# A change to a kernel

A Trainium2 kernel in raw Bass. Each change is traced through the code before it is run; then its result is given, and at the end why.

## The inputs

From the reference program:

~~~python
kernel_name = 'mk_xattn_ffn_d4_seqx_r8_3784f4'
~~~

The reference program's inputs, by name, type and shape:

~~~text
x: float32 [8, 256, 128]
ctx_1024: float32 [8, 512, 128]
fside_BxS2_0: float32 [8, 512]
mask_Bx1xSxS2_ik0: int32 [8, 1, 256, 512]
mask_BxS2_bf1: bool [8, 512]
L0_ffn_router_w: float32 [16, 128]
L0_ffn_router_b: float32 [16]
L0_ffn_w1: float32 [512, 128]
L0_ffn_b1: float32 [512]
L0_ffn_w2: float32 [128, 512]
L0_ffn_b2: float32 [128]
L1_xattn_Wv: float32 [128, 128]
L1_xattn_Wk: float32 [128, 128]
L1_xattn_Wq: float32 [128, 128]
L1_xattn_Wo: float32 [128, 128]
L1_xattn_bo: float32 [128]
L1_ffn_norm1_w: float32 [128]
L1_ffn_w1: float32 [512, 128]
L1_ffn_act_scale: float32 [1]
L1_ffn_act_bias: float32 [1]
L1_ffn_norm2_w: float32 [512]
L1_ffn_w2: float32 [128, 512]
L2_xattn_Wq: float32 [1024, 128]
L2_xattn_Wkv: float32 [2048, 128]
L2_xattn_Wout: float32 [128, 1024]
L2_xattn_b_out: float32 [128]
L2_ffn_wqkv: float32 [2, 128, 1536]
L2_ffn_q_scale: float32 [2, 64]
L2_ffn_k_scale: float32 [2, 64]
L2_ffn_wo: float32 [2, 512, 128]
L2_ffn_ln_g: float32 [2, 128]
L2_ffn_ln_b: float32 [2, 128]
L2_ffn_w1: float32 [2, 128, 682]
L2_ffn_b1: float32 [2, 682]
L2_ffn_w2: float32 [2, 341, 128]
L2_ffn_b2: float32 [2, 128]
L3_xattn_wq: float32 [128, 128]
L3_xattn_bq: float32 [128]
L3_xattn_wk: float32 [128, 128]
L3_xattn_bk: float32 [128]
L3_xattn_wv: float32 [128, 128]
L3_xattn_bv: float32 [128]
L3_xattn_wo: float32 [128, 128]
L3_xattn_bo: float32 [128]
L3_ffn_clip_x: float32 [1]
L3_ffn_clip_down: float32 [1]
L3_ffn_w_gate: float32 [352, 128]
L3_ffn_w_up: float32 [352, 128]
L3_ffn_w_down: float32 [128, 352]
~~~

## The kernel

This version passes the check below. Parts that the changes do not touch are left out, as marked.

~~~python
import numpy as np
import concourse.bass as bass
from concourse import mybir
from contextlib import ExitStack
F32 = mybir.dt.float32
BF16 = mybir.dt.bfloat16
I32 = mybir.dt.int32
U8 = mybir.dt.uint8
ACT = mybir.ActivationFunctionType
ALU = mybir.AluOpType
AX = mybir.AxisListType
P = 128
# ... lines 13 to 28 left out
        self.before = 0
# ... lines 30 to 178 left out
def load_constants(m, ctx):
# ... lines 180 to 207 left out
    for s in m.signals:
        s.before += {m.loaded: 32, m.tables_loaded: 0}.get(s, 2)
# ... lines 210 to 215 left out
class Norm:
# ... lines 217 to 252 left out
    def close(self, steps):
        m, t = self.m, self.tiles
        for s, n in ((m.row_stats, t), (m.row_moments, t), (m.var_eps, 2), (m.row_rstd, 2), (m.normed, t)):
            s.before += n * steps
# ... lines 257 to 386 left out
def l0_block_ffn(m):
# ... lines 388 to 392 left out
    NB, TOP, HC = 16, 4, 4
    LOW, CHOSEN = -3.0e38, 3.0e38
    T, BT = B * S, 512
    STEPS, TS = T // BT, BT // P
    with ExitStack() as ctx:
# ... lines 398 to 412 left out
        SPREAD = CHOICE + 2
# ... lines 414 to 649 left out
def pair_attention(m, tag, wq, wk, wv, wo, bo, bq=None, bk=None, bv=None, mask=None, mask_t=None, key_bias=None, follow=None):
# ... lines 651 to 663 left out
    XT, Q, K, V, MX, OT, ONT, OUT = range(8)
    jobs = []
    for b in range(B):
        if b == 0:
            jobs += [(-100, XT, 0, 0), (-99, Q, 0, 0)]
        elif b == 1:
            jobs += [(-14, XT, 1, 0), (-12, Q, 1, 0)]
        else:
            jobs += [(16 * b - 35, K, b, 0), (16 * b - 34, XT, b, 0), (16 * b - 32, Q, b, 0)]
        jobs += [(16 * b - 1, V, b, 0), (16 * b - 5, MX, b, 0), (16 * b + 2, MX, b, 1), (16 * b + 20, OT, b, 0),
                 (16 * b + 22, OT, b, 1), (16 * b + 24, ONT, b, 0), (16 * b + 25, OUT, b, 0)]
    jobs.sort()
    number = {j[1:]: n for n, j in enumerate(jobs)}
    filled_at = {h: job for h, *job in jobs}
# ... lines 678 to 680 left out
    with ExitStack() as ctx:
# ... lines 682 to 737 left out
        with nc.Block() as block:
# ... lines 739 to 831 left out
            def _(pool):
# ... lines 833 to 849 left out
                def split_keys(b):
                    pool.wait_ge(*is_drained(K, b, 0))
# ... lines 852 to 857 left out
                def split_queries(b):
                    pool.wait_ge(*is_drained(Q, b, 0))
# ... lines 860 to 907 left out
            def _(dve):
# ... lines 909 to 916 left out
                def scale(b):
                    dve.wait_ge(*m.row_rstd.after(min(b, 2) + 1))
                    if b >= 2:
                        dve.wait_ge(*is_filled(XT, b - 2, 0))
# ... lines 921 to 944 left out
                def add_output(b):
                    dve.wait_ge(*is_filled(OUT, b, 0))
# ... lines 947 to 955 left out
                dve.wait_ge(*is_drained(Q, 0, 0))
# ... lines 957 to 962 left out
                for t in range(-LEAD, LAST_SLOT + 1):
                    for j in range(2):
# ... lines 965 to 967 left out
                        job, b, n = filled_at.get(2 * t + j - 1, (None, 0, 0))
                        if job == OT:
                            normalise(b, n)
                        if job == OUT:
# ... lines 972 to 974 left out
                        if follow is not None:
                            at, offset = divmod(2 * t + j - FOLLOWED, 16)
                            if offset == 0 and 0 <= at < B - 1:
                                dve.wait_ge(*is_drained(OUT, at, 0))
                            if 0 <= at < B - 1:
                                follow.vector(dve, at, offset)
                dve.wait_ge(*m.misc_drained.after(len(jobs)))
# ... lines 982 to 986 left out
            def _(act):
# ... lines 988 to 999 left out
                def drain(job, b, half):
                    act.wait_ge(*is_filled(job, b, half))
                    drained = m.misc_drained.sem
                    if job == XT:
                        act.activation(xnT[b % 2][:], misc[:, 0:S], ACT.Copy).then_inc(drained, 1)
                    if job == Q:
                        if b >= 1:
                            act.wait_ge(*m.q_split.after(b))
                        if bq is None:
                            act.activation(q_all[:], misc[:, 0:S], ACT.Copy, scale=SC).then_inc(drained, 1)
                        else:
                            act.wait_ge(*m.ready_made.after(1))
                            act.activation(q_all[:], misc[:, 0:S], ACT.Identity, bias=bq_s[:, 0:1], scale=SC).then_inc(drained, 1)
                    if job == K:
                        if b >= 2:
                            act.wait_ge(*(m.k_split.after(b - 2) if b > 2 else first.all_split))
                        if bk is None:
                            act.activation(k_all, misc[:], ACT.Copy).then_inc(drained, 1)
                        else:
                            act.activation(k_all, misc[:], ACT.Identity, bias=bk_s[:, 0:1]).then_inc(drained, 1)
                    if job == V:
                        if b >= NV:
                            act.wait_ge(*m.pv_done.after(4 * (b - NV + 1)))
                        else:
                            act.wait_ge(*m.zeroed.after(2 * NV))
                        act.activation(v[b % NV][:].rearrange("p c (h w) -> p (c h) w", w=32)[:, :, 0:HD],
                                       misc[:].rearrange("p (n e) -> p n e", e=HD), ACT.Copy).then_inc(drained, 1)
                    if job == MX:
                        n = 2 * b + half
                        if n >= 2:
                            act.wait_ge(*landed(m.max_moved, n - 2, 32))
                        act.activation(mT[n % 2][:], misc[0:24, 0:S], ACT.Copy).then_inc(drained, 1)
                    if job == ONT:
                        act.activation(onT[:], misc[:, 0:S], ACT.Copy).then_inc(drained, 1)
                drain(XT, 0, 0)
                drain(Q, 0, 0)
# ... lines 1036 to 1040 left out
                for t in range(-LEAD, LAST_SLOT + 1):
                    for j in range(2):
# ... lines 1043 to 1047 left out
                        job, b, half = filled_at.get(2 * t + j - 1, (None, 0, 0))
                        if job not in (None, OT, OUT):
                            drain(job, b, half)
            @block.tensor
            def _(pe):
                def fill(job, b, half):
# ... lines 1054 to 1056 left out
                    if (job, b) == (XT, 1):
                        pe.wait_ge(*m.bo_spread.after(1))
                    if job == XT:
# ... lines 1060 to 1062 left out
                    if job == Q:
                        if b == 0:
                            pe.wait_ge(*m.qk_loaded.after(NQK))
                        pe.wait_ge(*is_drained(XT, b, 0))
                        ins = pe.matmul(misc[:, 0:S], wq_s[:], xnT[b % 2][:], start=True, stop=True)
                    if job == K:
                        pe.wait_ge(*ctx_landed(b))
                        ins = pe.matmul(misc[:], wk_s[:], ctx_of(b), start=True, stop=True)
                    if job == V:
# ... lines 1072 to 1086 left out
                    if job == OUT:
# ... lines 1088 to 1125 left out
                def outputs(group, c):
                    b, g = divmod(group, 4)
                    pe.wait_ge(*m.exp_done.after(2 * (2 * group + 1) + c // 2 + 1))
                    if c == 0:
                        if group:
                            pe.wait_ge(*m.pv_copied.after(group))
                        if g == 0:
                            pe.wait_ge(*is_drained(V, b, 0))
# ... lines 1134 to 1138 left out
                fill(XT, 0, 0)
                fill(Q, 0, 0)
                pe.wait_ge(*m.loaded.after(NLOAD))
                pe.wait_ge(*is_drained(Q, 0, 0))
# ... lines 1143 to 1161 left out
        for s, n in ((m.loaded, NLOAD), (m.qk_loaded, NQK), (m.row_stats, NT), (m.row_moments, NT), (m.var_eps, 3), (m.row_rstd, 3),
# ... lines 1163 to 1168 left out
                     (m.misc_filled, len(jobs)), (m.misc_drained, len(jobs)),
# ... lines 1170 to 1313 left out
class FirstLocal:
    SHIFT, TURN, QK, V = 0, 1, 2, 2 + 2 * TPB
    JOBS = V + TPB
# ... lines 1317 to 1343 left out
    def fill(self, pe, n, out, empty):
# ... lines 1345 to 1353 left out
                ins = pe.transpose(out[:, t * P:(t + 1) * P], self.hb[:, t, :], k["ident"])
            return ins
        if n == self.QK:
            pe.wait_ge(*m.local_loaded.after(48))
            pe.wait_ge(*empty(self.TURN))
        j, w = divmod(n - self.QK, 2) if n < self.V else (n - self.V, 2)
        return pe.matmul(out[:], self.hT[:, j * P:(j + 1) * P], self.wqkv[:, w * 512:(w + 1) * 512], start=True, stop=True)
    def drain(self, act, n, bank):
        if n == self.SHIFT:
            return act.activation(self.hb[:, :, D // 2:D], bank[:, 0:2 * TPB * D // 2].rearrange("p (t e) -> p t e", e=D // 2), ACT.Copy)
        if n == self.TURN:
            return act.activation(self.hT[:], bank[:], ACT.Copy)
        if n < self.V:
            j, w = divmod(n - self.QK, 2)
            return act.activation(self.qk[:, j, w].rearrange("p h e -> p (h e)"), bank[:], ACT.Copy)
        return act.activation(self.v[:, n - self.V, :], bank[:], ACT.Copy)
    def square(self, act, j, empty):
        for w in range(2):
            act.wait_ge(*empty(self.QK + 2 * j + w))
        act.activation(self.sq[j], self.qk[:, j].rearrange("p w h e -> p (w h e)"), ACT.Square).then_inc(self.m.local_squared.sem, 1)
    def power(self, pool, j):
        m, cols = self.m, slice(j * 2 * self.NH, (j + 1) * 2 * self.NH)
        pool.wait_ge(*m.local_squares_ready.after(j + 1))
        pool.tensor_tensor(self.rn[:, cols], self.ssc[:, cols], m.consts["minus_half"][:, 0:2 * self.NH], ALU.pow).then_inc(m.local_powers.sem, 1)
    def tables(self, dve):
        m, k, HD = self.m, self.m.consts, self.HD
        dve.wait_ge(*m.local_loaded.after(48))
        for w, (a, bb) in enumerate((("rot_qa", "rot_qb"), ("rot_ka", "rot_kb"))):
            sc = lambda lo, n: self.scales[:, w, lo:lo + n].unsqueeze(1).to_broadcast([P, TPB, n])
            fa = k[a].rearrange("p (t e) -> p t e", e=HD)
            fb = k[bb].rearrange("p (t e) -> p t e", e=HD)
            dve.tensor_tensor(self.ta[:, w], fa, sc(0, HD), ALU.mult).then_inc(m.local_tables.sem, 1)
            dve.tensor_tensor(self.tb[:, w, :, 0:32], fb[:, :, 0:32], sc(32, 32), ALU.mult).then_inc(m.local_tables.sem, 1)
            dve.tensor_tensor(self.tb[:, w, :, 32:64], fb[:, :, 32:64], sc(0, 32), ALU.mult).then_inc(m.local_tables.sem, 1)
    def copy_half(self, dve):
        dve.tensor_copy(self.hb[:, :, 0:D // 2], self.y[:, 0:2 * TPB, 0:D // 2]).then_inc(self.m.local_unshifted.sem, 1)
    def sum_squares(self, dve, j):
        m, NH = self.m, self.NH
        dve.wait_ge(*m.local_squared.after(j + 1))
        dve.tensor_reduce(self.ss[:, j, :], self.sq[j].rearrange("p (h e) -> p h e", e=self.HD), AX.X, ALU.add).then_inc(m.local_summed.sem, 1)
        dve.wait_ge(*m.local_summed.after(j + 1))
        dve.tensor_scalar(self.ssc[:, j * 2 * NH:(j + 1) * 2 * NH], self.ss[:, j, :], 1e-24, None, ALU.max).then_inc(m.local_squares_ready.sem, 1)
    def rotate(self, dve, j, empty):
        m, NH, HD = self.m, self.NH, self.HD
        dve.wait_ge(*m.local_tables.after(6))
        dve.wait_ge(*empty(self.QK + 2 * j + 1))
        dve.tensor_tensor(self.own[:, j], self.qk[:, j], self.ta[:, :, j, :].unsqueeze(2).to_broadcast([P, 2, NH, HD]), ALU.mult)\
            .then_inc(m.local_rotated.sem, 1)
        for w in range(2):
            for hf in range(2):
                to, of = slice(32 * hf, 32 * hf + 32), slice(32 - 32 * hf, 64 - 32 * hf)
                dve.tensor_tensor(self.other[j][:, w, :, to], self.qk[:, j, w, :, of], self.tb[:, w, j, to].unsqueeze(1).to_broadcast([P, NH, 32]),
                                  ALU.mult).then_inc(m.local_rotated.sem, 1)
    def normalise(self, dve, j):
        m, NH = self.m, self.NH
        flat = lambda t: t.rearrange("p w h e -> p (w h e)")
        dve.wait_ge(*m.local_rotated.after(5 * (j + 1)))
        dve.tensor_tensor(flat(self.own[:, j]), flat(self.own[:, j]), flat(self.other[j]), ALU.add).then_inc(m.local_added.sem, 1)
        dve.wait_ge(*m.local_added.after(j + 1))
        dve.wait_ge(*m.local_powers.after(j + 1))
        heads = self.own[:, j].rearrange("p w h e -> p (w h) e")
        dve.tensor_tensor(heads, heads, self.rn[:, j * 2 * NH:(j + 1) * 2 * NH].unsqueeze(2).to_broadcast([P, 2 * NH, self.HD]),
                          ALU.mult).then_inc(m.local_normed.sem, 1)
    def close(self):
        m = self.m
        for s, n in ((m.local_loaded, 48), (m.local_tables, 6), (m.local_unshifted, 1), (m.local_squared, TPB), (m.local_summed, TPB),
                     (m.local_squares_ready, TPB), (m.local_rotated, 5 * TPB), (m.local_added, TPB), (m.local_powers, TPB), (m.local_normed, TPB)):
            s.before += n
def wide_attention(m):
    nc, d, x, k = m.nc, m.dram, m.x, m.consts
    first = m.first_pairs
    local = m.local = FirstLocal(m, first)
    y = local.y
    hd, NG = 64, HEADS // 2
    ROUNDS = 2
    NC = NG // ROUNDS
    QB, KB = S // BLK, KV // BLK
    STEPS = ROUNDS * QB
    UNITS = 2 * STEPS
    RING = 2
# ... lines 1434 to 1451 stand in the diff
        return jobs
    before = [(XT, 0, 0), (Q, 0, 0), (Q, 0, 1)]
    steps = {(b, s): step_jobs(b, s) for b in range(B) for s in range(STEPS)}
    behind = [(LOCAL, B - 1, 6), (LOCAL, B - 1, 7), (OUT, B - 1, 0), (OUT, B - 1, 1)]
    jobs = before + [job for b in range(B) for s in range(STEPS) for job in steps[b, s]] + behind
    number = {job: n for n, job in enumerate(jobs)}
    with ExitStack() as ctx:
        sb = lambda name, shape, dt=F32: sbuf(m, ctx, f"{name}_l2x", shape, dt)
        st, mv = sb("st", [P, NT, 6]), sb("mv", [P, NT, 2])
        ve, rs = sb("ve", [P, NT]), sb("rs", [P, NT])
        out_st, out_mv = sb("out_st", [P, NT, 6]), sb("out_mv", [P, NT, 2])
        out_ve, out_rs = sb("out_ve", [P, NT]), sb("out_rs", [P, NT])
        xn = [sb(f"xn{u}", [P, TPB, D]) for u in range(2)]
        xnT = [sb(f"xnT{u}", [P, S]) for u in range(2)]
        wq, wk = first.wq, first.wk
        wo = sb("wo", [P, NG, D])
        bo = sb("bo", [P, D])
        key_u8 = sb("key_u8", [P, B * KV], U8)
        ctxT = [first.ctxT, sb("ctxT1", [P, KV])]
        q, kT, v = sb("q", [P, NG, S]), first.kT, first.values
        mask_b = [sb(f"mask_b{u}", [P, KV], BF16) for u in range(2)]
        nmax = sb("nmax", [P, 2, UNITS])
        sums = sb("sums", [P, ROUNDS, 2, QB])
        inv = sb("inv", [P, 2 * QB])
        spread = [sb(f"spread{r}", [P, 2 * QB, BLK]) for r in range(ROUNDS)]
        probs = [sb(f"probs{n}", [P, KV]) for n in range(4)]
        pT = [sb(f"pT{r}", [P, 2, KB, S]) for r in range(ROUNDS)]
        o = sb("o", [P, NG, S])
        scratch = [sb("scratch", [P, 2 * 512])[:], wq[:]]
        local.works_in(scratch, scratch)
        ring = [psum(m, ctx, f"ring{n}_l2x", [P, 512]) for n in range(RING)]
        s_ps = [psum(m, ctx, f"s_ps{n}_l2x", [P, KV]) for n in range(2)]
        pv_ps = psum(m, ctx, "pv_ps_l2x", [P, NC, 512])
        bank = lambda job: ring[number[job] % RING]
        fills = lambda job: m.filled[number[job] % RING].sem
        drains = lambda job: m.drained[number[job] % RING].sem
        free = lambda job: m.drained[number[job] % RING].after(number[job] // RING)
        full = lambda job: m.filled[number[job] % RING].after(number[job] // RING + 1)
        empty = lambda job: m.drained[number[job] % RING].after(number[job] // RING + 1)
        empty_local = lambda n: empty((LOCAL, B - 1, n))
        last_two = lambda of: sorted((job for job in of if job in number), key=lambda job: number[job])[-RING:]
        half = lambda f, b, r, n: [(f, b, i) for i in range(n * r // ROUNDS, n * (r + 1) // ROUNDS)]
        of_scores = lambda b, r: last_two(half(K, b, r, NG) + half(Q, b, r, NQ))
        of_values = lambda b, r: last_two(half(V, b, r, NV))
        def ahead(b, s):
            return (b, s + 1) if s + 1 < STEPS else (b + 1, 0)
        with nc.Block() as block:
            @block.sync
            def _(sp):
                def load_ctx(b):
                    sp.dma_start(ctxT[b % 2][:], d["ctxT"][:, b * KV:(b + 1) * KV]).then_inc(m.streamed[b % 2].sem, 16)
                sp.dma_start(key_u8[:], d["key_mask"][0].partition_broadcast(P)).then_inc(m.mask_landed[0].sem, 16)
                load_ctx(1)
                sp.dma_start(bo[:], d["L2_xattn_b_out"][0].partition_broadcast(P)).then_inc(m.bias_loaded.sem, 16)
                sp.dma_start(wo[:], d["L2_xattn_Wout"].rearrange("(g p) n -> p g n", p=P)).then_inc(m.loaded.sem, 16)
                for b in range(2, B):
                    if b > 2:
                        sp.wait_ge(*full((V, b - 2, NV - 1)))
                    load_ctx(b)
                local.load(sp, 0)
            @block.gpsimd
            def _(pool):
                def power(t0, t1, n):
                    pool.wait_ge(*m.var_eps.after(n))
                    pool.tensor_tensor(rs[:, t0:t1], ve[:, t0:t1], k["minus_half"][:, 0:t1 - t0], ALU.pow).then_inc(m.row_rstd.sem, 1)
                def add_bias(b):
                    pool.wait_ge(*m.normed.after(TPB * (b + 1)))
                    rows = x[:, TPB * b:TPB * (b + 1), :]
                    pool.tensor_tensor(rows, rows, bo[:].unsqueeze(1).to_broadcast([P, TPB, D]), ALU.add).then_inc(m.bias_added.sem, 1)
                def spread_inv(n):
                    pool.wait_ge(*m.sums_inverted.after(n + 1))
                    if n >= ROUNDS:
                        pool.wait_ge(*m.pv_done.after(n - 1))
                    pool.tensor_tensor(spread[n % ROUNDS][:], inv[:].unsqueeze(2).to_broadcast([P, 2 * QB, BLK]),
                                       k["eye32"].unsqueeze(1).to_broadcast([P, 2 * QB, BLK]), ALU.mult).then_inc(m.inv_spread.sem, 1)
                def out_power(b):
                    cols = slice(TPB * b, TPB * (b + 1))
                    pool.wait_ge(*m.out_eps.after(b + 1))
                    pool.tensor_tensor(out_rs[:, cols], out_ve[:, cols], k["minus_half"][:, 0:TPB], ALU.pow).then_inc(m.out_rstd.sem, 1)
# ... lines 1531 to 1546 left out
            def _(dve):
# ... lines 1548 to 1555 left out
                def scale(b):
                    dve.wait_ge(*m.row_rstd.after(1 if b == 0 else 2))
                    if b >= 2:
                        dve.wait_ge(*full((XT, b - 2, 0)))
                    for t in range(TPB * b, TPB * (b + 1)):
                        dve.tensor_scalar(xn[b % 2][:, t % TPB, :], x[:, t, :], mv[:, t, 0:1], rs[:, t:t + 1], ALU.subtract, ALU.mult)\
                            .then_inc(m.normed.sem, 1)
                def convert_mask(b):
                    if b >= 2:
                        dve.wait_ge(*m.max_ready.after(UNITS * (b - 1)))
                    dve.tensor_scalar(mask_b[b % 2][:], key_u8[:, b * KV:(b + 1) * KV], 0.0, -1e30, ALU.is_equal, ALU.mult)\
                        .then_inc(m.mask_ready.sem, 1)
                def maxima(b, s):
                    if s == 0:
                        dve.wait_ge(*m.mask_ready.after(b + 1))
                    for w in range(2):
                        n = 2 * s + w
                        dve.wait_ge(*m.scores_ready.after(UNITS * b + n + 1))
                        if UNITS * b + n >= 4:
                            dve.wait_ge(*m.turned.after(UNITS * b + n - 3))
                        dve.tensor_tensor_reduce(out=probs[n % 4][:], in0=s_ps[w][:], in1=mask_b[b % 2][:], scale=-1.0, scalar=3e38,
                                                 op0=ALU.add, op1=ALU.min, accum_out=nmax[:, b % 2, n:n + 1]).then_inc(m.max_ready.sem, 1)
                def turn_probs(b, s):
                    r, qb = divmod(s, QB)
                    n = ROUNDS * b + r
                    if qb == 0 and n >= ROUNDS:
                        dve.wait_ge(*m.pv_done.after(n - 1))
                    for w in range(2):
                        unit = 2 * s + w
                        dve.wait_ge(*m.probs_ready.after(UNITS * b + unit + 1))
                        dve.transpose(pT[r][:, w, :, BLK * qb:BLK * (qb + 1)], probs[unit % 4][:].rearrange("p (k t) -> p k t", t=BLK))\
                            .then_inc(m.turned.sem, 1)
                def invert_sums(n):
                    dve.wait_ge(*m.probs_ready.after(2 * QB * (n + 1)))
                    if n >= 1:
                        dve.wait_ge(*m.inv_spread.after(n))
                    dve.reciprocal(inv[:], sums[:, n % ROUNDS].rearrange("p w q -> p (w q)")).then_inc(m.sums_inverted.sem, 1)
                def normalise_outputs(n):
                    rows = o[:, NC * (n % ROUNDS):NC * (n % ROUNDS + 1), :]
                    dve.wait_ge(*m.inv_copied.after(n + 1))
                    dve.tensor_tensor(rows, pv_ps[:, :, 0:S], rows, ALU.mult).then_inc(m.pv_copied.sem, 1)
                def drain(job):
                    f, b, j = job
                    if f == OUT:
                        dve.wait_ge(*m.bias_added.after(b + 1))
                        dve.wait_ge(*full(job))
                        rows = x[:, TPB * b + j, :]
                        dve.tensor_tensor(rows, bank(job)[:, 0:D], rows, ALU.add).then_inc(drains(job), 1)
                def out_moments(b):
                    for j in range(TPB):
                        dve.wait_ge(*empty((OUT, b, j)))
                    for t in range(TPB * b, TPB * (b + 1)):
                        dve.bn_stats(out_st[:, t, :], x[:, t, :]).then_inc(m.out_stats.sem, 1)
                    dve.wait_ge(*m.out_stats.after(TPB * (b + 1)))
                    for t in range(TPB * b, TPB * (b + 1)):
                        dve.bn_aggr(out_mv[:, t, :], out_st[:, t, :]).then_inc(m.out_moments.sem, 1)
                    dve.wait_ge(*m.out_moments.after(TPB * (b + 1)))
                    cols = slice(TPB * b, TPB * (b + 1))
                    dve.tensor_scalar(out_ve[:, cols], out_mv[:, cols, 1], LN_EPS, None, ALU.add).then_inc(m.out_eps.sem, 1)
                def out_scale(b):
                    dve.wait_ge(*m.out_rstd.after(b + 1))
                    for t in range(TPB * b, TPB * (b + 1)):
                        dve.tensor_scalar(y[:, t, :], x[:, t, :], out_mv[:, t, 0:1], out_rs[:, t:t + 1], ALU.subtract, ALU.mult)\
                            .then_inc(m.out_normed.sem, 1)
                moments(0, TPB)
                scale(0)
                moments(TPB, NT)
                dve.memset(local.y_padded[:, 0:TPB, :], 0.0).then_inc(m.zeroed.sem, 1)
                dve.wait_ge(*m.mask_landed[0].after(16))
                convert_mask(0)
                maxima(0, 0)
                scale(1)
                for b in range(B):
                    for s in range(STEPS):
                        n = ROUNDS * b + s // QB
                        if ahead(b, s)[0] < B:
                            maxima(*ahead(b, s))
                        turn_probs(b, s)
                        if s % QB == 0 and n >= 2:
                            normalise_outputs(n - 2)
                        if s % QB == 0 and n >= 1:
                            invert_sums(n - 1)
                        for job in steps[b, s]:
                            drain(job)
                        if s == 13 and b > 0:
                            out_moments(b - 1)
                        if s == 15 and b > 0:
                            out_scale(b - 1)
                        if s == 6 and b + 1 < B:
                            convert_mask(b + 1)
                        if s == 10 and b + 2 < B:
                            scale(b + 2)
                        if b + 1 == B and s == 9:
                            dve.wait_ge(*m.out_normed.after(2 * TPB))
                            local.copy_half(dve)
                            local.tables(dve)
                        if b + 1 == B and s == 14:
                            local.sum_squares(dve, 0)
                normalise_outputs(LAST - 1)
                invert_sums(LAST)
                dve.wait_ge(*m.scores_ready.after(UNITS * B))
                local.rotate(dve, 0, empty_local)
                local.sum_squares(dve, 1)
                local.rotate(dve, 1, empty_local)
                local.normalise(dve, 0)
                normalise_outputs(LAST)
                local.normalise(dve, 1)
                for job in behind:
                    drain(job)
                out_moments(B - 1)
                out_scale(B - 1)
            @block.scalar
            def _(act):
                def drain(job):
                    f, b, n = job
                    if f == OUT:
                        return
                    act.wait_ge(*full(job))
                    if f == XT:
                        ins = act.activation(xnT[b % 2][:], bank(job)[:, 0:S], ACT.Copy)
                    if f == Q:
                        ins = act.activation(q[:, 2 * n:2 * n + 2, :].rearrange("p g s -> p (g s)"), bank(job)[:], ACT.Copy, scale=hd ** -0.5)
                    if f == K:
                        ins = act.activation(kT[:, n, :], bank(job)[:], ACT.Copy)
                    if f == V:
                        ins = act.activation(first.place_values(n), bank(job)[:], ACT.Copy)
                    if f == LOCAL:
                        ins = local.drain(act, n, bank(job))
                    ins.then_inc(drains(job), 1)
                    if f == LOCAL and n in (local.QK + 1, local.QK + 3):
                        local.square(act, (n - local.QK) // 2, empty_local)
                def exponentials(b, s):
                    r, qb = divmod(s, QB)
                    if qb == 0 and ROUNDS * b + r >= ROUNDS:
                        act.wait_ge(*m.sums_inverted.after(ROUNDS * b + r - 1))
                    for w in range(2):
                        n = 2 * s + w
                        act.wait_ge(*m.max_ready.after(UNITS * b + n + 1))
                        act.activation(probs[n % 4][:], probs[n % 4][:], ACT.Exp, bias=nmax[:, b % 2, n:n + 1], scale=-1.0,
                                       accum_out=sums[:, r, w, qb:qb + 1]).then_inc(m.probs_ready.sem, 1)
                def copy_inv(n):
                    b, r = divmod(n, ROUNDS)
                    act.wait_ge(*m.pv_done.after(n + 1))
                    if b >= 1:
                        for j in range(TPB):
                            act.wait_ge(*full((OUT, b - 1, j)))
                    act.activation(o[:, NC * r:NC * (r + 1), :], pv_ps[:, :, S:2 * S], ACT.Copy).then_inc(m.inv_copied.sem, 1)
                for job in before:
                    drain(job)
                exponentials(0, 0)
                for b in range(B):
                    for s in range(STEPS):
# ... lines 1708 to 1717 stand in the diff
                copy_inv(LAST)
            @block.tensor
            def _(pe):
                def fill(job):
                    f, b, n = job
                    if f == XT:
                        pe.wait_ge(*m.normed.after(TPB * (b + 1)))
                    if f == Q and n == 0:
                        pe.wait_ge(*empty((XT, b, 0)))
                    if f == K and n == 0:
                        pe.wait_ge(*m.streamed[b % 2].after(16 * ((b - 1) // 2 + 1)))
                    if f == V:
                        r = n // (NV // ROUNDS)
                        if n % (NV // ROUNDS) == 0:
                            pe.wait_ge(*m.pv_done.after(ROUNDS * (b - 1) + r + 1))
                    if f == OUT and n == 0:
                        if b == 0:
                            pe.wait_ge(*m.loaded.after(16))
                        pe.wait_ge(*m.pv_copied.after(ROUNDS * (b + 1)))
                    if f == LOCAL and n == local.SHIFT:
                        pe.wait_ge(*m.out_normed.after(2 * TPB))
                    if number[job] >= RING:
                        pe.wait_ge(*free(job))
                    out = bank(job)
                    if f == LOCAL:
                        ins = local.fill(pe, n, out, empty_local)
                    if f == XT:
                        for j in range(TPB):
                            ins = pe.transpose(out[:, j * P:(j + 1) * P], xn[b % 2][:, j, :], k["ident"])
                    if f == Q:
                        for e in range(2):
                            g = 2 * n + e
                            ins = pe.matmul(out[:, e * S:(e + 1) * S], wq[:, g * P:(g + 1) * P], xnT[b % 2][:], start=True, stop=True)
                    if f == K:
                        ins = pe.matmul(out[:], wk[:, n * P:(n + 1) * P], ctxT[b % 2][:], start=True, stop=True)
                    if f == V:
                        ins = first.project_values(pe, n, out, ctxT[b % 2])
                    if f == OUT:
                        for g in range(NG):
                            ins = pe.matmul(out[:, 0:D], o[:, g, n * P:(n + 1) * P], wo[:, g, :], start=(g == 0), stop=(g == NG - 1))
                    ins.then_inc(fills(job), 1)
                def scores(b, s):
                    r, qb = divmod(s, QB)
                    if qb == 0:
                        for of in of_scores(b, r):
                            pe.wait_ge(*empty(of))
                    if (b, s) > (0, 0):
                        pe.wait_ge(*m.max_ready.after(UNITS * b + 2 * s))
                    for w in range(2):
                        rows = slice(hd * w, hd * (w + 1))
                        for c in range(NC):
                            g = NC * r + c
                            ins = pe.matmul(s_ps[w][BLK * c:BLK * (c + 1), :], q[rows, g, BLK * qb:BLK * (qb + 1)], kT[rows, g, :],
                                            start=True, stop=True)
                        ins.then_inc(m.scores_ready.sem, 1)
                def outputs(n, blocks):
                    b, r = divmod(n, ROUNDS)
                    for kb in blocks:
                        if kb == 0:
                            pe.wait_ge(*m.turned.after(2 * QB * (n + 1)))
                            if n:
                                pe.wait_ge(*m.pv_copied.after(n))
                            for of in of_values(b, r):
                                pe.wait_ge(*empty(of))
                        for c in range(NC):
                            for w in range(2):
                                pe.matmul(pv_ps[hd * w:hd * (w + 1), c, 0:S], v[BLK * c:BLK * (c + 1), r, kb, hd * w:hd * (w + 1)],
                                          pT[r][BLK * c:BLK * (c + 1), w, kb, :], start=(kb == 0), stop=(kb == KB - 1))
                    if blocks[-1] == KB - 1:
                        pe.wait_ge(*m.inv_spread.after(n + 1))
                        for c in range(NC):
                            for w in range(2):
                                ins = pe.matmul(pv_ps[hd * w:hd * (w + 1), c, S:2 * S], k["ones"][BLK * c:BLK * (c + 1), 0:hd],
                                                spread[r][BLK * c:BLK * (c + 1), QB * w:QB * (w + 1), :].rearrange("p q t -> p (q t)"),
                                                start=True, stop=True)
                        ins.then_inc(m.pv_done.sem, 1)
                for job in before:
                    fill(job)
                scores(0, 0)
                for b in range(B):
                    for s in range(STEPS):
# ... lines 1799 to 1801 left out
                        for job in steps[b, s]:
                            fill(job)
                        if n >= 1 and s % QB in blocks_of:
                            outputs(n - 1, blocks_of[s % QB])
# ... lines 1806 to 1808 left out
        for n in range(RING):
            for s in (m.filled[n], m.drained[n]):
                s.before += len(range(n, len(jobs), RING))
# ... lines 1812 to 1938 left out
def l1_bit_ffn(m):
# ... lines 1940 to 1942 left out
    STEPS = 4
# ... lines 1944 to 1947 left out
    with ExitStack() as ctx:
# ... lines 1949 to 1965 left out
        jobs = []
        for i in range(STEPS):
            jobs += [("hidden", TS * i + j) for j in range(TS)]
            lo = (VALUES if i < 2 else KEYS)[0] + TS * (i % 2)
            jobs += [("pairs", n) for n in range(lo, lo + TS)]
        number = {job: n for n, job in enumerate(jobs)}
        with nc.Block() as block:
# ... lines 1973 to 2059 left out
            def _(act):
# ... lines 2061 to 2083 left out
                def copy_pairs(i):
# ... lines 2085 to 2087 left out
                    for n in range(lo, lo + TS):
                        act.wait_ge(*m.filled[n % TS].after(n // TS + 1))
                        act.activation(pairs.place(jobs[n][1]), ring[n % TS][:], ACT.Copy).then_inc(m.drained[n % TS].sem, 1)
# ... lines 2091 to 2112 left out
            def _(pe):
# ... lines 2114 to 2129 left out
                def project_pairs(i):
# ... lines 2131 to 2133 left out
                    for n in range(lo, lo + TS):
                        free(n)
                        pairs.product(pe, jobs[n][1], ring[n % TS][:]).then_inc(m.filled[n % TS].sem, 1)
# ... lines 2137 to 2186 left out
        for s in m.filled[0:TS] + m.drained[0:TS]:
            s.before += len(jobs) // TS
# ... lines 2189 to 2204 left out
def local_attention(m, layer):
# ... lines 2206 to 2208 left out
    NG = NH // 2
# ... lines 2210 to 2212 left out
    QK = 0
    TURN = QK + 2 * TPB
    V = TURN + 2 * TPB
    LAST = V + TPB
    SUMS = LAST + 1
    SPREAD = SUMS + 1
    OUT = SPREAD + NG // 2
    GROUP = OUT + 1
    PER = GROUP + NG - 1
    STEPS = NH // 2
    due = [[QK, QK + 1, QK + 2, LAST],
           [TURN, TURN + 1, TURN + 2, TURN + 3, SUMS, GROUP],
           [SPREAD, SPREAD + 1, QK + 3, V, GROUP + 1],
           [V + 1, OUT, GROUP + 2]]
# ... lines 2227 to 2230 left out
    AHEAD_OF_LOOP = [(0, f) for f in range(TURN, V)] + [(1, f) for f in range(QK, TURN)]
    CHAIN = 3 * TPB
    with ExitStack() as ctx:
# ... lines 2234 to 2272 left out
        with nc.Block() as block:
# ... lines 2274 to 2320 left out
            def _(dve):
# ... lines 2322 to 2345 left out
                def drain(i, u, f, at):
                    if SPREAD <= f < OUT:
                        if f == SPREAD:
                            dve.wait_ge(*(ring.empty(*turn(i, u, LAST)) if i is not PAIRS else ring.empty(PAIRS, 0, 0)))
                        dve.wait_ge(*ring.full(*at))
                        g = 2 * (f - SPREAD)
                        og = o[1 - u][:, g:g + 2, :].rearrange("p g t -> p (g t)")
                        dve.tensor_tensor(og, ring.bank(*at[1:])[:], og, ALU.mult).then_inc(ring.drains(*at[1:]), 1)
                    if f == OUT:
                        dve.wait_ge(*ring.full(*at))
                        rows = m.y_padded[:, bass.ds(TPB * (2 * i + u), TPB), :]
                        dve.tensor_tensor(rows, ring.bank(*at[1:])[:, 0:TPB * D].rearrange("p (t d) -> p t d", d=D), rows, ALU.add)\
                            .then_inc(ring.drains(*at[1:]), 1)
# ... lines 2359 to 2377 left out
                def attend(i, u, left=2):
                    b = 2 * i + u
                    at = lambda f: turn(i, u, f)
                    for s in range(STEPS):
# ... lines 2382 to 2393 left out
                        if s == 2:
                            for f in range(SPREAD, OUT):
                                drain(i, u, f, turn(i, u, f))
                            if left >= 2:
                                normalise(b + 2, 0)
                        if s == 3:
# ... lines 2400 to 2402 left out
                            drain(i, u, OUT, turn(i, u, OUT))
# ... lines 2404 to 2409 left out
                for n, f in enumerate(range(LAST, GROUP)):
                    drain(PAIRS, 0, f, (PAIRS, 0, n))
            @block.scalar
            def _(act):
# ... lines 2414 to 2417 left out
                def drain(i, u, f, at, unused=False):
                    if unused:
                        act.wait_ge(*ring.full(*at))
                        act.sem_inc(ring.drains(*at[1:]), 1)
                        return
                    if QK <= f < TURN:
                        j, w = divmod(f - QK, 2)
                        act.wait_ge(*ring.full(*at))
                        act.activation(qk[:, j, w].rearrange("p h e -> p (h e)"), ring.bank(*at[1:])[:], ACT.Copy)\
                            .then_inc(ring.drains(*at[1:]), 1)
                    if TURN <= f < V and (f - TURN) % 2 == 0:
                        cols = slice((f - TURN) // 2 * P, ((f - TURN) // 2 + 1) * P)
                        act.wait_ge(*ring.full(*at))
                        act.activation(q[1 - u][:, :, cols], ring.bank(*at[1:])[:].rearrange("p (g t) -> p g t", t=P), ACT.Copy)\
                            .then_inc(ring.drains(*at[1:]), 1)
                    if TURN <= f < V and (f - TURN) % 2:
                        j = (f - TURN) // 2
                        act.wait_ge(*ring.full(*at))
                        act.activation(kT[1 - u][:, :, j * P:(j + 1) * P], ring.bank(*at[1:])[:].rearrange("p (g t) -> p g t", t=P), ACT.Copy)\
                            .then_inc(ring.drains(*at[1:]), 1)
                    if V <= f < LAST:
                        act.wait_ge(*ring.full(*at))
                        act.activation(v[1 - u][:, f - V, :], ring.bank(*at[1:])[:], ACT.Copy).then_inc(ring.drains(*at[1:]), 1)
                    if f == SUMS:
                        act.wait_ge(*ring.full(*at))
                        act.activation(invT[0:3 * HEADS, :], ring.bank(*at[1:])[0:3 * HEADS, 0:S], ACT.Copy).then_inc(ring.drains(*at[1:]), 1)
                    if f == LAST or f >= GROUP:
                        act.wait_ge(*ring.full(*at))
                        to = o[1 - u][:, NG - 1, :] if f == LAST else o[u][:, f - GROUP, :]
                        act.activation(to, ring.bank(*at[1:])[:, 0:S], ACT.Copy).then_inc(ring.drains(*at[1:]), 1)
                for b, f in AHEAD_OF_LOOP:
                    drain(-1, 1, f, prepared(b, f))
# ... lines 2450 to 2472 left out
                def attend(i, u, left=2):
                    b = 2 * i + u
                    for s in range(STEPS):
# ... lines 2476 to 2479 left out
                        for f in sooner:
                            drain(i, u, f, turn(i, u, f), unused=f < (LAST, TURN, 0)[left])
                        if s + 1 < STEPS or left >= 1:
                            exponentials(*ahead(i, u, s + 1))
                        for f in due[s][len(sooner):]:
                            if f in (QK, QK + 2) and left >= 2:
                                act.wait_ge(*m.rotated.after(4 * TPB * (b + 1) + 4 * (f // 2 + 1)))
                            drain(i, u, f, turn(i, u, f), unused=f < (LAST, TURN, 0)[left])
                            if f in (QK + 1, QK + 3) and left >= 2:
                                square(b + 2, (f - QK) // 2, lambda f: turn(i, u, f))
                            if f == V + 1 and left >= 1:
# ... lines 2491 to 2496 left out
                for n, f in enumerate(range(LAST, GROUP)):
                    drain(PAIRS, 0, f, (PAIRS, 0, n))
            @block.tensor
            def _(pe):
                def fill(i, u, f, at, prepares=None, unused=False):
# ... lines 2502 to 2514 left out
                    elif f < V:
# ... lines 2516 to 2522 left out
                    elif f < LAST:
                        j = f - V
# ... lines 2525 to 2533 left out
                    elif SPREAD <= f < OUT:
# ... lines 2535 to 2540 left out
                    elif f == OUT:
                        pe.wait_ge(*ring.free(*at))
                        pe.wait_ge(*(ring.empty(*turn(i, u, OUT - 1)) if i is not PAIRS else ring.empty(PAIRS, 0, OUT - 1 - LAST)))
# ... lines 2544 to 2570 left out
                for f in range(TURN, V):
# ... lines 2572 to 2592 left out
                def attend(i, u, left=2):
                    b = 2 * i + u
                    for s in range(STEPS):
                        if s + 1 == STEPS and left >= 1:
                            for f in range(TURN, V):
# ... lines 2598 to 2609 left out
                    for f in range(V, LAST):
# ... lines 2611 to 2625 left out
def gelu_ffn(m, layer, total=None):
# ... lines 2627 to 2635 left out
    NB, TB = T // BT, BT // P
    RING = 4
    half = D // 2
    with ExitStack() as ctx:
# ... lines 2640 to 2655 left out
        SHIFT, HIDDEN, LOCAL = range(3)
        behind = {(2, 0): [0], (2, 1): [1], (2, 2): [2, 3], (3, 0): [4, 5], (3, 1): [6], (3, 2): [7]} if local else {}
        jobs = [(SHIFT, i) for i in range(NB)]
        for i in range(NB):
            for c in range(NC):
                jobs += [(HIDDEN, i, c, 0), (HIDDEN, i, c, 1)] + [(LOCAL, n) for n in behind.get((i, c), ())]
        index = {job: n for n, job in enumerate(jobs)}
# ... lines 2663 to 2672 left out
        with nc.Block() as block:
# ... lines 2674 to 2769 left out
            def _(act):
# ... lines 2771 to 2786 left out
                def drain_local(i, c):
                    for n in behind.get((i, c), ()):
                        at = index[LOCAL, n]
                        act.wait_ge(*full(at))
                        local.drain(act, n, bank(at)).then_inc(drains(at), 1)
# ... lines 2792 to 2805 left out
            def _(pe):
# ... lines 2807 to 2841 left out
                def fill_local(i, c):
                    for n in behind.get((i, c), ()):
# ... lines 2844 to 2866 left out
        for n in range(RING):
            for s in (m.filled[n], m.drained[n]):
                s.before += len(range(n, len(jobs), RING))
# ... lines 2870 to 2881 left out
def l3_quantised_ffn(m):
# ... lines 2883 to 2886 left out
    NB, TB = T // BT, BT // P
# ... lines 2888 to 3170 left out
~~~

## The check

Each version is built for the chip and then run in the instruction-level simulator with its race detector on. The run must end, and the outputs must be finite and agree with the reference within bounds. A version can fail by a data race, a semaphore race, a deadlock, NaN or inf, wrong values, a read of memory that it has not written, or a refusal by the build. The simulator fills memory that was never written with NaN and refuses most reads of bytes that still belong to an earlier tile.

## Change 1, to the kernel above

~~~diff
--- before.py
+++ after.py
@@ -1434,18 +1434,20 @@
     LAST = ROUNDS * B - 1
     XT, Q, K, V, OUT, LOCAL = range(6)
     NQ, NV = NG // 2, 2 * CPB
-    this_batch = {0: [(K, 4), (K, 5), (K, 6)], 1: [(K, 7)], 2: [(Q, 2)], 3: [(Q, 3)], 4: [(V, 0)], 5: [(V, 1)], 6: [(V, 2)], 7: [(V, 3)],
-                  14: [(V, 4), (V, 5)], 15: [(V, 6), (V, 7)]}
-    next_batch = {7: [(XT, 0)], 8: [(K, 0), (K, 1), (K, 2)], 9: [(K, 3)], 11: [(Q, 0)], 13: [(Q, 1)]}
+    this_batch = {1: [(K, 4), (K, 5)], 2: [(K, 6), (K, 7)], 4: [(Q, 2), (Q, 3)], 6: [(V, 0), (V, 1)], 8: [(V, 2), (V, 3)],
+                  14: [(V, 4)], 15: [(V, 5)]}
+    after_batch = {0: [(V, 6), (V, 7)]}
+    next_batch = {6: [(XT, 0)], 9: [(K, 0), (K, 1)], 10: [(K, 2)], 12: [(K, 3)], 14: [(Q, 0)], 15: [(Q, 1)]}
     last_batch = {10: [(OUT, 0)], 12: [(OUT, 1)]}
-    end_values = {8: [(V, 4), (V, 5)], 9: [(V, 6), (V, 7)]}
+    end_values = {8: [(V, 2), (V, 3)], 9: [(V, 4), (V, 5)], 10: [(V, 6), (V, 7)]}
     for_local = {10: [0], 11: [1], 12: [2], 13: [3], 14: [4], 15: [5]}
-    blocks_of = {1: range(0, 3), 2: range(3, 6), 3: range(6, 8), 4: range(8, 10), 5: range(10, 12), 6: range(12, 14), 7: range(14, 16)}
+    blocks_of = {3: range(0, 5), 5: range(5, 10), 7: range(10, 16)}
     def step_jobs(b, s):
         end = b + 1 == B
         jobs = [(f, b - 1, n) for f, n in last_batch.get(s, ()) if b > 0]
         own = end_values if end and s >= QB else this_batch
         jobs += [(f, b, n) for f, n in own.get(s, ()) if b > 0 or f == Q]
+        jobs = [(f, b - 1, n) for f, n in after_batch.get(s, ()) if b > 1] + jobs
         jobs += [(f, b + 1, n) for f, n in next_batch.get(s, ()) if not end]
         if end:
             jobs += [(LOCAL, b, n) for n in for_local.get(s, ())]
@@ -1708,10 +1710,10 @@
                         n = ROUNDS * b + s // QB
                         if ahead(b, s)[0] < B:
                             exponentials(*ahead(b, s))
+                        for job in steps[b, s]:
+                            drain(job)
                         if s % QB == 0 and n >= 2:
                             copy_inv(n - 2)
-                        for job in steps[b, s]:
-                            drain(job)
                 copy_inv(LAST - 1)
                 for job in behind[0:TPB]:
                     drain(job)
~~~

### Trace

1. Hunks, in order.
   - `this_batch`: K 4-7 to steps 1-2, Q 2-3 to step 4, V 0-3 to steps 6 and 8, V 4 to 14, V 5 to 15. This touches ring banks, `kT`, `q`, `v` and `m.filled`/`m.drained`.
   - `after_batch`: V 6-7 of b-1 at step 0.
   - `next_batch`: XT at 6, K 0-3 at 9, 9, 10, 12, Q 0 at 14, Q 1 at 15.
   - `end_values`: V 2-7 at 8, 9, 10.
   - `blocks_of`: three pieces at 3, 5, 7, on `pv_ps`.
   - `step_jobs`: the `after_batch` jobs go in front.
   - Scalar queue: `drain` loop now precedes `copy_inv(n - 2)`.

2. Sizes. `misc[:, 0:S]` and two Q halves per 512 bank give S=256. `scratch` pairs [P, 1024] with `wq`, so NG=8, NC=4, NQ=4. With BLK=32, QB=8, STEPS=16, UNITS=32, KB=16. The V index `n // (NV // ROUNDS)` with V up to 7 gives NV=8.

3. Are all V jobs present once? Middle batch: 0,1 at 6; 2,3 at 8; 4 at 14; 5 at 15; 6,7 at step 0 of b+1 (guard `b > 1`, so source batch is at least 1). Last batch: 0,1 at 6 from `this_batch`, since `s >= QB` is false, then 2-7 from `end_values`. Batch 0 has none, as `b > 0 or f == Q` drops them. The set is complete.

4. Does V overwrite values still being read? V 0 waits `m.pv_done.after(2(b-1)+1)`, met by `outputs` at (b-1, 15). V 4 waits for 2(b-1)+2, met at (b, 7); its earliest fill is step 9 in the last batch or 14 otherwise. Readers: `outputs(2b)` starts at (b, 11) and waits `empty` of V 2 and 3 from step 8; `outputs(2b+1)` starts at (b+1, 3) and waits on V 6 and 7 from (b+1, 0). These waits are reachable.

5. Blocks: 0-4, 5-9, 10-15 cover 16, and only the last satisfies `blocks[-1] == KB - 1`, so `pv_done` still rises once per round. That count is sound.

6. Round 1 scores: `scores(b, 8)` belongs to step 7, as the one ahead. It waits for the last two among K 4-7 and Q 2-3, which are Q 2 and Q 3 from step 4. They are filled and drained earlier on both queues.

7. Round 0 scores of the next batch: does the same lead hold? Take b=0, s=15. `ahead(0, 15)` is (1, 0). `of_scores(1, 0)` takes K 0-3 and Q 0-1 of batch 1 and keeps the two highest numbers. K 3 is at (0, 12), Q 0 at (0, 14), Q 1 at (0, 15). The kept pair is Q 0 and Q 1. So `scores(1, 0)` executes `pe.wait_ge(*empty(of))` for (Q, 1, 1).

8. Who raises that count? `ins.then_inc(drains(job), 1)` in the scalar queue's `drain`, reached through `steps[0, 15]` = [(Q, 1, 1)]. In that queue the printed order at (0, 15) is `exponentials(*ahead(b, s))` first and the drain loop after it. `exponentials(1, 0)` waits `m.max_ready.after(33)`. The 33rd increment comes from `maxima(1, 0)` on the vector queue, which waits `m.scores_ready.after(33)`. That comes only from `scores(1, 0)`, which waits for the drain of (Q, 1, 1).

9. The cycle is drain of Q 1, behind exponentials, behind maxima, behind scores, behind drain of Q 1. Could another increment fill the wait? `empty` asks for `number // RING + 1` on one parity's semaphore; each job of that parity adds one and later jobs drain later still. No. The Trainium skill's account of the sequencer has instructions read in sequence, and ScalarE's queue is strict FIFO, so the later drain cannot overtake the blocked ACTIVATE. The old table had Q 1 at step 13, two steps before the wait.

10. The tensor queue's lines 1799-1801 are left out; wherever `scores` stands there, the scalar side alone closes the cycle.

11. Remaining hunk: at step 0, are the moved drains ahead of `copy_inv(n - 2)` a problem? V 6-7 of b-1 need only fills, whose `free` waits concern earlier drains; the drain at (b, 8) is alike. V's own `pv_done` waits were met before. `copy_inv` shares no ring bank with them. Nothing fails here.

12. Weighing: the moves of V, K and the blocks trace cleanly, but Q 1 at step 15 comes one step too late for the one-step lead. The cycle holds on every schedule and stops the kernel at the end of batch 0, before the reordered `copy_inv` code is reached. The forecast is a deadlock.

Verdict before the run: it deadlocks (chance of passing: 3 in 100).

### Result

The version deadlocked.

~~~text
DeadlockException: Deadlock detected!
simulate(): machine quiescent with 20 timeline(s) still parked — deadlock:
  core 0 I-6673: parked on SemWait { wait: SyncWait { sync_type: semaphore, id: 110, ant_name: Some("bank0_filled"), wait_mode: sem_ge_imm, wait_value: Some(40), wait_reg: None }, receive_overhead_ns: 0 }
  core 0 I-6699: parked on SemWait { wait: SyncWait { sync_type: semaphore, id: 134, ant_name: Some("sums_inverted"), wait_mode: sem_ge_imm, wait_value: Some(28), wait_reg: None }, receive_overhead_ns: 35 }
  core 0 I-6985: parked on SemWait { wait: SyncWait { sync_type: semaphore, id: 127, ant_name: Some("scores_ready"), wait_mode: sem_ge_imm, wait_value: Some(53), wait_reg: None }, receive_overhead_ns: 11 }
  core 0 I-8513: parked on SemWait { wait: SyncWait { sync_type: semaphore, id: 128, ant_name: Some("max_ready"), wait_mode: sem_ge_imm, wait_value: Some(53), wait_reg: None }, receive_overhead_ns: 8 }
[cut]
~~~

## Trying a fix

Steps 7 to 9 found it: `(Q, 1)` at 15. `scores_ready` 53 and `max_ready` 53 are waits in `maxima(1, 0)` and `exponentials(1, 0)`, each `after(33)` if 20 came before. The tensor line is cut. A repair must drain Q 1 by step 14.

~~~diff
--- before.py
+++ after.py
@@ -1438,5 +1438,5 @@
                   14: [(V, 4)], 15: [(V, 5)]}
     after_batch = {0: [(V, 6), (V, 7)]}
-    next_batch = {6: [(XT, 0)], 9: [(K, 0), (K, 1)], 10: [(K, 2)], 12: [(K, 3)], 14: [(Q, 0)], 15: [(Q, 1)]}
+    next_batch = {6: [(XT, 0)], 9: [(K, 0), (K, 1)], 10: [(K, 2)], 12: [(K, 3)], 14: [(Q, 0), (Q, 1)]}
     last_batch = {10: [(OUT, 0)], 12: [(OUT, 1)]}
     end_values = {8: [(V, 2), (V, 3)], 9: [(V, 4), (V, 5)], 10: [(V, 6), (V, 7)]}
~~~

At step 14 the scalar queue drains Q 0 and Q 1 before it reaches `exponentials(b + 1, 0)`. The two jobs are now adjacent in every batch, so the two waits of `scores` cover both ring banks. Step 14 then holds V 4 as well, and Q 1 waits for the drain of V 4, which needs nothing later. The job total is unchanged. The left-out lines and the late V 6 and V 7 remain the risk. Chance of passing: 85 in 100.

The patched version passed the check.

The run confirms that Q 1 at step 14 cures the deadlock in the simulator; the patched version was not run on a chip. It gives up only the place of Q 1 at step 15, and adds no wait. "Step 14 then holds V 4 as well" is false for batch 0, which has no V jobs in this table. "A repair must drain Q 1 by step 14" holds while the scalar loop keeps `exponentials(*ahead(b, s))` in front of the drains of its step. No run tested the V moves, `blocks_of` or the `copy_inv` order alone.

## Why change 1 failed

A drain that a look-ahead needs has to stand in its queue before the look-ahead instruction. The rule follows from the printed scalar loop, where `exponentials(*ahead(b, s))` precedes the drains of the same step, and from the wait on `empty(of)` in `scores`. Before the change Q 1 was drained at step 13, ahead of `exponentials(1, 0)` at step 15.

A chip would hang too (not run): the Trainium skill's PSUM and TensorE pages make ScalarE strict FIFO, and its hang guide names unsatisfiable semaphore waits as a cause.

The trace in hindsight. The forecast of a deadlock was right, and steps 7 to 9 decided it. Step 8 omits the earlier wait on `sums_inverted.after(1)`, which `invert_sums(0)` at (0, 8) meets. The sizes in step 2 are inferred from printed shapes, since their definitions are left out. Step 6, and the placing of `scores` in step 7, lean on the left-out tensor lines, but step 10 shows that the scalar order suffices. The patched version keeps the V moves, the new `blocks_of` and the `copy_inv` order, so its pass agrees with steps 3 to 5 and 11, which found no fault in these, for all of them together in the simulator.

To carry over. When a job table feeding a pipeline with a one-step lead is rearranged, check for each moved job that its drain is issued on its queue before the look-ahead instruction whose chain of waits needs it, above all at the last step before a new round or batch, here steps 7 and 15.
